# Re-timing the beat schedule for the last gate projection, the C and dt projections and the FFN up projections in a pipelined Mamba + SwiGLU kernel

A Trainium2 kernel in raw Bass, reviewed for correctness before it was run.

## The reference

~~~python
import numpy as np
import jax
import jax.numpy as jnp
def _softmax(x, axis=-1):
    return jax.nn.softmax(x, axis=axis)
def _gelu(x):
    return jax.nn.gelu(x, approximate=True)
def _silu(x):
    return jax.nn.silu(x)
def _sigmoid(x):
    return jax.nn.sigmoid(x)
def _layernorm(x, axis=-1, eps=1e-05):
    m = jnp.mean(x, axis=axis, keepdims=True)
    v = jnp.var(x, axis=axis, keepdims=True)
    return (x - m) / jnp.sqrt(v + eps)
def _scatter_add(tgt, idx, src, axis=0):
    return tgt.at[idx].add(src)
def _segment_sum(src, seg, n):
    return jax.ops.segment_sum(src, seg, n)
kernel_name = 'mk_seq_postln_d1_jaxref_r4_5884d6'
def setup_inputs(seed: int=0):
    np.random.seed(seed)
    _w = jnp.asarray
    def _L0_attn_setup():
        import jax, jax.numpy as jnp
        import numpy as np
        D_MODEL = 256
        N_STATE = 16
        D_INNER = 2 * D_MODEL
        DT_RANK = (D_MODEL + 15) // 16
        K_CONV = 4
        B, L = (1, 256)
        def _causal_dw_conv(x, w, b):
            K = w.shape[1]
            xp = jnp.pad(x, ((0, 0), (K - 1, 0), (0, 0)))
            Lx = x.shape[1]
            out = b
            for k in range(K):
                out = out + xp[:, k:k + Lx, :] * w[:, k]
            return out
        def _selective_scan(u, delta, A, Bm, Cm, D):
            dA = jnp.exp(delta[..., None] * A)
            dBu = delta[..., None] * Bm[:, :, None, :] * u[..., None]
            dA_t = jnp.moveaxis(dA, 1, 0)
            dBu_t = jnp.moveaxis(dBu, 1, 0)
            C_t = jnp.moveaxis(Cm, 1, 0)
            def step(h, inp):
                dA_i, dBu_i, C_i = inp
                h = dA_i * h + dBu_i
                y = jnp.einsum('bdn,bn->bd', h, C_i)
                return (h, y)
            h0 = jnp.zeros(u.shape[:1] + A.shape, dtype=u.dtype)
            _, ys = jax.lax.scan(step, h0, (dA_t, dBu_t, C_t))
            y = jnp.moveaxis(ys, 0, 1)
            return y + u * D
        key = jax.random.key(seed)
        ks = jax.random.split(key, 9)
        s = lambda fan_in: 1.0 / np.sqrt(fan_in)
        x = jax.random.normal(ks[0], (B, L, D_MODEL), dtype=jnp.float32)
        W_in = jax.random.normal(ks[1], (D_MODEL, 2 * D_INNER), dtype=jnp.float32) * s(D_MODEL)
        conv_w = jax.random.normal(ks[2], (D_INNER, K_CONV), dtype=jnp.float32) * s(K_CONV)
        conv_b = jnp.zeros((D_INNER,), dtype=jnp.float32)
        W_x = jax.random.normal(ks[3], (D_INNER, DT_RANK + 2 * N_STATE), dtype=jnp.float32) * s(D_INNER)
        W_dt = jax.random.normal(ks[4], (DT_RANK, D_INNER), dtype=jnp.float32) * s(DT_RANK)
        b_dt = jax.random.normal(ks[5], (D_INNER,), dtype=jnp.float32) * 0.01
        A_log = jnp.log(jnp.broadcast_to(jnp.arange(1, N_STATE + 1, dtype=jnp.float32), (D_INNER, N_STATE)))
        D = jnp.ones((D_INNER,), dtype=jnp.float32)
        W_out = jax.random.normal(ks[6], (D_INNER, D_MODEL), dtype=jnp.float32) * s(D_INNER)
        return {'x': x, 'W_in': W_in, 'conv_w': conv_w, 'conv_b': conv_b, 'W_x': W_x, 'W_dt': W_dt, 'b_dt': b_dt, 'A_log': A_log, 'D': D, 'W_out': W_out}
    _L0_attn_in = _L0_attn_setup()
    def _L0_ffn_setup():
        import jax, jax.numpy as jnp
        import numpy as np
        DIM = 256
        HIDDEN = 768
        SCALE = 1.0 / 127.0
        def _dequant(w_int, dtype):
            return w_int.astype(dtype) * jnp.asarray(SCALE, dtype)
        key = jax.random.key(seed)
        k_x, k_g, k_u, k_d = jax.random.split(key, 4)
        x = jax.random.normal(k_x, (4, 512, DIM), dtype=jnp.float32)
        w_gate = jax.random.randint(k_g, (HIDDEN, DIM), -127, 128, dtype=jnp.int32)
        w_up = jax.random.randint(k_u, (HIDDEN, DIM), -127, 128, dtype=jnp.int32)
        w_down = jax.random.randint(k_d, (DIM, HIDDEN), -127, 128, dtype=jnp.int32)
        return {'x': x, 'w_gate': w_gate, 'w_up': w_up, 'w_down': w_down}
    _L0_ffn_in = _L0_ffn_setup()
    _d = {'L0_attn_x': _L0_attn_in['x'], 'L0_attn_W_in': _L0_attn_in['W_in'], 'L0_attn_conv_w': _L0_attn_in['conv_w'], 'L0_attn_conv_b': _L0_attn_in['conv_b'], 'L0_attn_W_x': _L0_attn_in['W_x'], 'L0_attn_W_dt': _L0_attn_in['W_dt'], 'L0_attn_b_dt': _L0_attn_in['b_dt'], 'L0_attn_A_log': _L0_attn_in['A_log'], 'L0_attn_D': _L0_attn_in['D'], 'L0_attn_W_out': _L0_attn_in['W_out'], 'L0_ffn_w_gate': _L0_ffn_in['w_gate'], 'L0_ffn_w_up': _L0_ffn_in['w_up'], 'L0_ffn_w_down': _L0_ffn_in['w_down']}
    _x0 = _d['L0_attn_x']
    _d['L0_attn_x'] = jax.random.normal(jax.random.fold_in(jax.random.key(seed), 1), (4, 2048, 256), dtype=_x0.dtype)
    del _x0
    return _d
def reference(L0_attn_x, L0_attn_W_in, L0_attn_conv_w, L0_attn_conv_b, L0_attn_W_x, L0_attn_W_dt, L0_attn_b_dt, L0_attn_A_log, L0_attn_D, L0_attn_W_out, L0_ffn_w_gate, L0_ffn_w_up, L0_ffn_w_down):
    def _L0_attn_ref(x, W_in, conv_w, conv_b, W_x, W_dt, b_dt, A_log, D, W_out):
        import jax, jax.numpy as jnp
        import numpy as np
        D_MODEL = 256
        N_STATE = 16
        D_INNER = 2 * D_MODEL
        DT_RANK = (D_MODEL + 15) // 16
        K_CONV = 4
        B, L = (1, 256)
        def _causal_dw_conv(x, w, b):
            K = w.shape[1]
            xp = jnp.pad(x, ((0, 0), (K - 1, 0), (0, 0)))
            Lx = x.shape[1]
            out = b
            for k in range(K):
                out = out + xp[:, k:k + Lx, :] * w[:, k]
            return out
        def _selective_scan(u, delta, A, Bm, Cm, D):
            dA = jnp.exp(delta[..., None] * A)
            dBu = delta[..., None] * Bm[:, :, None, :] * u[..., None]
            dA_t = jnp.moveaxis(dA, 1, 0)
            dBu_t = jnp.moveaxis(dBu, 1, 0)
            C_t = jnp.moveaxis(Cm, 1, 0)
            def step(h, inp):
                dA_i, dBu_i, C_i = inp
                h = dA_i * h + dBu_i
                y = jnp.einsum('bdn,bn->bd', h, C_i)
                return (h, y)
            h0 = jnp.zeros(u.shape[:1] + A.shape, dtype=u.dtype)
            _, ys = jax.lax.scan(step, h0, (dA_t, dBu_t, C_t))
            y = jnp.moveaxis(ys, 0, 1)
            return y + u * D
        silu = jax.nn.silu
        x_and_res = x @ W_in
        x_in, res = jnp.split(x_and_res, 2, axis=-1)
        x_conv = silu(_causal_dw_conv(x_in, conv_w, conv_b))
        x_dbl = x_conv @ W_x
        dt, Bm, Cm = jnp.split(x_dbl, [DT_RANK, DT_RANK + N_STATE], axis=-1)
        delta = jax.nn.softplus(dt @ W_dt + b_dt)
        A = -jnp.exp(A_log)
        y = _selective_scan(x_conv, delta, A, Bm, Cm, D)
        return y * silu(res) @ W_out
    def _L0_ffn_ref(x, w_gate, w_up, w_down):
        import jax, jax.numpy as jnp
        import numpy as np
        DIM = 256
        HIDDEN = 768
        SCALE = 1.0 / 127.0
        def _dequant(w_int, dtype):
            return w_int.astype(dtype) * jnp.asarray(SCALE, dtype)
        wg = _dequant(w_gate, x.dtype)
        wu = _dequant(w_up, x.dtype)
        wd = _dequant(w_down, x.dtype)
        gate = jnp.einsum('bsd,hd->bsh', x, wg)
        up = jnp.einsum('bsd,hd->bsh', x, wu)
        h = jax.nn.silu(gate) * up
        return jnp.einsum('bsh,dh->bsd', h, wd)
    x = L0_attn_x
    x = _layernorm(x + _L0_attn_ref(x, L0_attn_W_in, L0_attn_conv_w, L0_attn_conv_b, L0_attn_W_x, L0_attn_W_dt, L0_attn_b_dt, L0_attn_A_log, L0_attn_D, L0_attn_W_out), axis=-1)
    x = _layernorm(x + _L0_ffn_ref(x, L0_ffn_w_gate, L0_ffn_w_up, L0_ffn_w_down), axis=-1)
    return x
_drawn_inputs = setup_inputs
def setup_inputs(seed=0):
    import zlib
    import numpy as np
    out = dict(_drawn_inputs(seed))
    spreads = {'L0_attn_conv_b': (0.0, 0.1), 'L0_attn_D': (1.0, 0.2)}
    factors = {'L0_attn_b_dt': 8.0}
    for name, (base, spread) in spreads.items():
        noise = np.random.default_rng([zlib.crc32(name.encode()), seed]).standard_normal(out[name].shape)
        drawn = base * np.exp(spread * noise) if base else spread * noise
        out[name] = jnp.asarray(drawn.astype(out[name].dtype))
    for name, factor in factors.items():
        out[name] = (out[name] * factor).astype(out[name].dtype)
    return out
~~~

## The kernel before

This version failed with a data race:

~~~text
RaceCondition: Single-core race (core 0)
WRITE(xt_s) without proper synchronization with prior op READ(xt_s) which is PE instruction #302, but this WRITE is only synchronized with PE instructions through #292. The current op is SDMA packets on HWDGE queue of SP (qSPDynamicHW) engines 0,1,2,3,4,5,6,7,8,9,10,11,12,13,14,15 (#28 on engine 0).
Prior Instruction I-735 :  PE Matmult wait:S[delta_ready]>=5 out=[dt.float32@fill2_set:[[512, 128], [1, 512]]] in=[dt.float32@xt_s_set:[[1024, 128], [1, 512]], dt.float32@win_s_set+896:[[2048, 128], [1, 128]]] start_tensor_calc=True stop_tensor_calc=False tile_size=(128, 128) tile_position=(0, 0) 
Current Instruction I-93 :  SP DMACopy wait:S[dbu_ready]>=56 out=[dt.float32@xt_s_set:[[1024, 128], [512, 2], [1, 512]]] in=[dt.float32@x_t_set+1024:[[8192, 128], [1048576, 2], [1, 512]]] queue=qSPDynamicHW mode=Copy oob_is_err=True cce_op=AluOpType.bypass single_packet=False ant_dge_precooked=True  update:S[xt_loaded]+=16
~~~

~~~python
from contextlib import ExitStack
import concourse.bass as bass
from concourse import mybir
F32 = mybir.dt.float32
I32 = mybir.dt.int32
ALU = mybir.AluOpType
ACT = mybir.ActivationFunctionType
P = 128
T = 512
TT = T // P
KCONV = 4
HALO = KCONV - 1
LN_EPS = 1e-5
W_SCALE = 1.0 / 127.0
EXP_SET = "natural_log_exp_and_others"
SILU_SET = "silu_and_others"
FILL_AT = {"xin0": (0, 0), "xin1": (1, 2), "yt0": (4,), "yt1": (5,), "yt2": (6,), "xin2": (6, 7), "yt3": (7,),
           "xin3": (8, 8), "conv0": (9, 10, 10, 11), "conv1": (12, 12, 13, 14), "o0": (14, 14, 15, 15),
           "o1": (15, 16, 16, 16), "o2": (16, 17, 17, 17), "o3": (18, 18, 18, 18), "conv2": (19, 19, 20, 21),
           "conv3": (21, 22, 23, 23), "x1t0": (24,), "x1t1": (24,), "res0": (24, 25), "gate0": (26, 26),
           "gate1": (27, 28), "gate2": (28, 29), "gate3": (30, 30), "gate4": (31, 32), "gate5": (32, 33),
           "res1": (34, 34), "res2": (35, 36), "dtb": (36, 37, 38, 38), "ct": (39, 39, 39, 39), "dt0": (40,),
           "up0": (40, 41), "up1": (42, 42), "up2": (43, 44), "dt1": (44,), "up3": (45, 46), "up4": (46, 47),
           "up5": (48, 48), "dt2": (49,), "res3": (50, 50), "down0": (51, 51, 51, 52, 52, 52), "dt3": (53,),
           "down1": (53, 53, 54, 54, 54, 55), "down2": (55, 55, 55, 56, 56, 56), "down3": (57, 57, 57, 57, 58, 58)}
FILLS = list(FILL_AT)
FRONT = ("xin", "conv", "res", "dtb", "ct", "dt")
F_FILLS = [name for name in FILLS if name.rstrip("0123456789") in FRONT]
K_FILLS = [name for name in FILLS if name not in F_FILLS]
NF, NK = len(F_FILLS), len(K_FILLS)
F_AT = {name: n for n, name in enumerate(F_FILLS)}
K_AT = {name: n for n, name in enumerate(K_FILLS)}
FILL_BANKS, HT_BANKS = 3, 3
TURN_AT = (0, 0, 1, 2)
ACT_LAG, DVE_LAG, POOL_LAG = 3, 1, 5
def filled(names, beat, lag):
    return [name for name in names if FILL_AT[name][-1] == beat - lag]
STATS1 = FILL_AT["o3"][-1] + DVE_LAG
RSTD1, SHIFT1, NORM1 = STATS1 + ACT_LAG, STATS1 + 2, STATS1 + 2 + ACT_LAG
STATS2 = FILL_AT["down3"][-1] + DVE_LAG
RSTD2, SHIFT2, NORM2 = STATS2 + 1, STATS2 + 2, STATS2 + 3
SILU_U = FILL_AT["conv3"][-1] + ACT_LAG
SILU_G = FILL_AT["gate5"][-1] + ACT_LAG
SILU_Z = FILL_AT["res3"][-1] + ACT_LAG
AHEAD = 4
SILUS = sorted((SILU_U, SILU_Z, SILU_G))
DT_LAG = 3
GATE_Y = [FILL_AT[f"yt{m}"][-1] + DVE_LAG + POOL_LAG for m in range(4)]
TIMES_U = [min(60 + m, FILL_AT[f"dt{m}"][-1] + DT_LAG + POOL_LAG) for m in range(4)]
assert NORM2 < 64 and all(b - a > AHEAD + 1 for a, b in zip(SILUS, SILUS[1:]))
assert max(FILL_AT[f"dt{m}"][-1] for m in range(4)) + DT_LAG < 64
def mamba_swiglu(nc, x, x_t, w_in, conv_w, conv_b, w_x, w_dt, b_dt, a_log, d_skip, w_out, w_gate_t, w_up_t,
                 w_down_t, out):
    rows, DM = x.shape
    DI = w_out.shape[0]
    NS = a_log.shape[1]
    R = w_dt.shape[0]
    HID = w_down_t.shape[0]
    SEQ = 2048
    NCH = rows // T
    PER_SEQ = SEQ // T
    KK, DB, HB = DM // P, DI // P, HID // P
    NH = NS * DB
    NHT = NS * TT
    PIECE = 2
    NB = NS // PIECE
    assert NH == NHT and DB == TT == 4 and KK == 2 and HB == 6 and NS == 16 and R == 16
    DBU = 4
    x_flat = x.rearrange("r d -> (r d)")
    out_flat = out.rearrange("r d -> (r d)")
    xt_v = x_t.rearrange("(k p) s -> p k s", p=P)
    b_rows = nc.dram_tensor("b_rows", [NS, T], F32, kind="Internal").ap()
    with ExitStack() as ctx:
        def sb(name, shape, dt=F32):
            return ctx.enter_context(nc.sbuf_tensor(name, shape, dt))
        def bank(name):
            return ctx.enter_context(nc.psum_tensor(name, [P, T], F32))
        def sem(name):
            return ctx.enter_context(nc.semaphore(name))
        win_s = sb("win_s", [P, KK, 2 * DI])
        wx_s = sb("wx_s", [P, DB, 48])
        wc_s = sb("wc_s", [P, DB, NS])
        wdt_s = sb("wdt_s", [R + 1, DI])
        wout_s = sb("wout_s", [P, DB, DM])
        wg_s = sb("wg_s", [P, KK, HID])
        wu_s = sb("wu_s", [P, KK, HID])
        wd_s = sb("wd_s", [P, HB, DM])
        convw_s = sb("convw_s", [P, DB, KCONV])
        convb_s = sb("convb_s", [P, DB])
        a_s = sb("a_s", [P, DB, NS])
        d_s = sb("d_s", [P, DB])
        diag = sb("diag", [P, DB, KCONV, P])
        ident = sb("ident", [P, P])
        eps_s = sb("eps_s", [P, 1])
        xt_s = sb("xt_s", [P, KK, T])
        xin = sb("xin", [P, DB, HALO + T + HALO])
        u = sb("u", [P, 2, DB, T])
        z = sb("z", [P, 2, DB, T])
        delta = sb("delta", [P, 2, DB, T])
        du = sb("du", [P, 2, DB, T])
        xd = sb("xd", [48, T])
        ct = sb("ct", [P, 2, TT, NS])
        brep = sb("brep", [P, 2, PIECE, T])
        dbu = sb("dbu", [P, DBU, T])
        da_ahead = sb("da_ahead", [P, AHEAD, T])
        h = sb("h", [P, 2, DB, T])
        carry = sb("carry", [P, 2, NS, DB])
        acc = sb("acc", [P, 2, TT, DI])
        kb = sb("kb", [P, HB, T])
        xr = sb("xr", [P, 2, TT, DM])
        x1t = sb("x1t", [P, KK, T])
        bn = sb("bn", [P, TT, 6])
        mean_gap, mean2, sq = sb("mean_gap", [P, TT]), sb("mean2", [P, TT]), sb("sq", [P, TT])
        rstd = sb("rstd", [P, TT])
        nmr = sb("nmr", [P, TT])
        da = [bank(f"da{n}") for n in range(2)]
        ht = [bank(f"ht{n}") for n in range(HT_BANKS)]
        fill_banks = [bank(f"fill{n}") for n in range(FILL_BANKS)]
        win_loaded, conv_loaded, w_loaded = sem("win_loaded"), sem("conv_loaded"), sem("w_loaded")
        ident_zero, ident_ready, tiles_set = sem("ident_zero"), sem("ident_ready"), sem("tiles_set")
        diag_ready, a_exp, a_ready, w_ready = sem("diag_ready"), sem("a_exp"), sem("a_ready"), sem("w_ready")
        da_ready, dbu_ready, h_ready = sem("da_ready"), sem("dbu_ready"), sem("h_ready")
        ht_ready, acc_done = sem("ht_ready"), sem("acc_done")
        carry_saved, carry_reset = sem("carry_saved"), sem("carry_reset")
        xt_loaded, fp_ready, xin_ready = sem("xt_loaded"), sem("fp_ready"), sem("xin_ready")
        res_raw, conv_raw, u_ready, z_ready = sem("res_raw"), sem("conv_raw"), sem("u_ready"), sem("z_ready")
        xd_ready, ct_ready, softplus_step = sem("xd_ready"), sem("ct_ready"), sem("softplus_step")
        delta_ready, du_ready, b_written = sem("delta_ready"), sem("du_ready"), sem("b_written")
        b_loaded = [sem(f"b_loaded{n}") for n in range(2)]
        xr_loaded = [sem(f"xr_loaded{n}") for n in range(2)]
        kp_ready, skip_done = sem("kp_ready"), sem("skip_done")
        y_ready, res1_done, x1t_ready = sem("y_ready"), sem("res1_done"), sem("x1t_ready")
        gate_raw, gate_ready, hid_ready = sem("gate_raw"), sem("gate_ready"), sem("hid_ready")
        res2_done, bn_done, stats_ready = sem("res2_done"), sem("bn_done"), sem("stats_ready")
        stats_step = sem("stats_step")
        rstd_step, nmr_ready, x1_ready = sem("rstd_step"), sem("nmr_ready"), sem("x1_ready")
        o_ready, out_stored = sem("o_ready"), sem("out_stored")
        block = ctx.enter_context(nc.Block())
        def after(eng, semaphore, value):
            if not isinstance(value, int) or value > 0:
                eng.wait_ge(semaphore, value)
        def fill_bank(name):
            return fill_banks[FILLS.index(name) % FILL_BANKS]
        def ahead(beat):
            for start in SILUS:
                if start < beat <= start + AHEAD:
                    return beat - start - 1
            return None
        def steps(eng, step):
            step(0, 0, None)
            with eng.Fori(0, (NCH - 2) // 2) as j:
                step(2 * j + 1, 1, j)
                step(2 * j + 2, 0, j)
            step(NCH - 1, 1, None)
        @block.sync
        def _(sp):
            def load_xt(token):
                sp.dma_start(xt_s[:, :, :], xt_v[:, :, bass.ds(token, T)]).then_inc(xt_loaded, 16)
            def tokens(flat, start):
                return flat[bass.ds(start, T * DM)].rearrange("(t p d) -> p t d", p=P, t=TT)
            def load_x(c, par):
                sp.dma_start(xr[:, par, :, :], tokens(x_flat, c * (T * DM))).then_inc(xr_loaded[par], 16)
            def write_b(c):
                for half in range(2):
                    after(sp, b_loaded[half], 8 * NB * c)
                after(sp, xd_ready, 2 * c + 2)
                sp.dma_start(b_rows, xd[32:32 + NS, :]).then_inc(b_written, 16)
            def spread_b(c, p, later=0):
                if p == 0:
                    after(sp, b_written, c * 16 + 16 * (later + 1))
                else:
                    after(sp, dbu_ready, c * NH + (later * NH + (p - 1) * PIECE * DB))
                sp.dma_start(brep[:, p % 2, :, :],
                             b_rows[p * PIECE:(p + 1) * PIECE, :].partition_broadcast(P)).then_inc(b_loaded[p % 2], 16)
            load_xt(0)
            sp.dma_start(win_s[:, :, :], w_in.rearrange("(k p) n -> p k n", p=P)).then_inc(win_loaded, 16)
            sp.dma_start(convw_s[:, :, :], conv_w.rearrange("(m p) k -> p m k", p=P)).then_inc(conv_loaded, 16)
            sp.dma_start(convb_s[:, :], conv_b).then_inc(conv_loaded, 16)
            w_x_v = w_x.rearrange("(m p) n -> p m n", p=P)
            sp.dma_start(wx_s[:, :, 0:R], w_x_v[:, :, 0:R]).then_inc(w_loaded, 16)
            sp.dma_start(wx_s[:, :, 32:32 + NS], w_x_v[:, :, R:R + NS]).then_inc(w_loaded, 16)
            sp.dma_start(wc_s[:, :, :], w_x_v[:, :, R + NS:R + 2 * NS]).then_inc(w_loaded, 16)
            sp.dma_start(wdt_s[0:R, :], w_dt).then_inc(w_loaded, 16)
            sp.dma_start(wdt_s[R:R + 1, :], b_dt.rearrange("(a n) -> a n", a=1)).then_inc(w_loaded, 16)
            sp.dma_start(a_s[:, :, :], a_log.rearrange("(m p) n -> p m n", p=P)).then_inc(w_loaded, 16)
            sp.dma_start(d_s[:, :], d_skip).then_inc(w_loaded, 16)
            sp.dma_start(wout_s[:, :, :], w_out.rearrange("(m p) n -> p m n", p=P)).then_inc(w_loaded, 16)
            for tile, w in ((wg_s, w_gate_t), (wu_s, w_up_t), (wd_s, w_down_t)):
                sp.dma_start(tile[:, :, :].bitcast(I32), w.rearrange("(k p) n -> p k n", p=P)).then_inc(w_loaded, 16)
            load_x(0, 0)
            load_x(1, 1)
            after(sp, fp_ready, F_AT["res3"] + 1)
            load_xt(T)
            write_b(0)
            spread_b(0, 0)
            spread_b(0, 1)
            def step(i, par, j):
                first, last = [isinstance(i, int) and i == c for c in (0, NCH - 1)]
                for p in range(2, NB):
                    spread_b(i, p)
                if not last:
                    write_b(i + 1)
                    after(sp, dbu_ready, i * NH + (NB - 1) * PIECE * DB)
                    load_xt((i + 2) % NCH * T)
                    spread_b(i, 0, 1)
                    spread_b(i, 1, 1)
                if not first:
                    sp.wait_ge(o_ready, TT * i)
                    sp.dma_start(tokens(out_flat, (i - 1) * (T * DM)), xr[:, 1 - par, :, :]).then_inc(out_stored, 16)
                if not first and not last:
                    sp.wait_ge(out_stored, 16 * i)
                    load_x(i + 1, 1 - par)
            steps(sp, step)
            after(sp, o_ready, TT * NCH)
            sp.dma_start(tokens(out_flat, (NCH - 1) * T * DM), xr[:, (NCH - 1) % 2, :, :]).then_inc(out_stored, 16)
            sp.wait_ge(xt_loaded, 16 * (NCH + 1))
            sp.wait_ge(out_stored, 16 * NCH)
            sp.wait_ge(b_written, 16 * NCH)
        @block.tensor
        def _(pe):
            taken = {}
            for m in range(4):
                taken[f"xin{m}"] = (xin_ready, DB + 1, m + 2)
                taken[f"conv{m}"] = (conv_raw, DB, m + 1)
                taken[f"res{m}"] = (res_raw, DB, m + 1)
                taken[f"dt{m}"] = (delta_ready, DB, m + 1)
                taken[f"yt{m}"] = (skip_done, DB, m + 1)
                taken[f"o{m}"] = (res1_done, TT, m + 1)
                taken[f"down{m}"] = (res2_done, TT, TT + m + 1)
            taken["dtb"] = (xd_ready, 2, 2)
            taken["ct"] = (ct_ready, 1, 1)
            for k in range(KK):
                taken[f"x1t{k}"] = (x1t_ready, KK, k + 1)
            for m in range(HB):
                taken[f"gate{m}"] = (gate_raw, HB, m + 1)
                taken[f"up{m}"] = (hid_ready, HB, m + 1)
            def wait_bank(i, name):
                n, back_by, seen = FILLS.index(name), 0, False
                while True:
                    n -= FILL_BANKS
                    if n < 0:
                        n = max(k for k in range(len(FILLS)) if (k - n) % FILL_BANKS == 0)
                        back_by += 1
                        if isinstance(i, int) and i - back_by < -1:
                            return
                    front = FILLS[n] in F_FILLS
                    later = (1 if front else -1) - back_by
                    if isinstance(i, int) and not 0 <= i + later < NCH or not front and seen:
                        continue
                    s, per, count = taken[FILLS[n]]
                    pe.wait_ge(s, i * per + (later * per + count))
                    if front or not back_by:
                        return
                    seen = True
            def in_proj(c, name, m, k):
                if k == 0:
                    pe.wait_ge(xt_loaded, 16 * (c + 1))
                    wait_bank(c - 1, name)
                mm = nc.tensor.matmul(fill_bank(name)[:, :], win_s[:, k, m * P:(m + 1) * P], xt_s[:, k, :],
                                      start=(k == 0), stop=(k == KK - 1))
                if k == KK - 1:
                    mm.then_inc(fp_ready, 1)
            def conv(c, name, m, k):
                if k == 0:
                    pe.wait_ge(xin_ready, c * (DB + 1) + m + 2)
                    wait_bank(c - 1, name)
                mm = nc.tensor.matmul(fill_bank(name)[:, :], diag[:, m, k, :], xin[:, m, k:k + T],
                                      start=(k == 0), stop=(k == KCONV - 1))
                if k == KCONV - 1:
                    mm.then_inc(fp_ready, 1)
            def dt_b(c, par, m):
                if m == 0:
                    pe.wait_ge(u_ready, c + 1)
                    wait_bank(c - 1, "dtb")
                mm = nc.tensor.matmul(fill_bank("dtb")[0:48, :], wx_s[:, m, :], u[:, par, m, :],
                                      start=(m == 0), stop=(m == DB - 1))
                if m == DB - 1:
                    mm.then_inc(fp_ready, 1)
            def c_rows(c, par, t):
                if t == 0:
                    wait_bank(c - 1, "ct")
                for m in range(DB):
                    mm = nc.tensor.matmul(fill_bank("ct")[:, t * NS:(t + 1) * NS], u[:, par, m, t * P:(t + 1) * P],
                                          wc_s[:, m, :], start=(m == 0), stop=(m == DB - 1))
                if t == TT - 1:
                    mm.then_inc(fp_ready, 1)
            def dt_proj(c, name, m):
                pe.wait_ge(xd_ready, 2 * c + 1)
                wait_bank(c - 1, name)
                nc.tensor.matmul(fill_bank(name)[:, :], wdt_s[:, m * P:(m + 1) * P], xd[0:R + 1, :],
                                 start=True, stop=True).then_inc(fp_ready, 1)
            def turn_sum(c, name, par, m):
                pe.wait_ge(acc_done, (c + 1) * NHT)
                wait_bank(c + 1, name)
                for t in range(TT):
                    mm = nc.tensor.transpose(fill_bank(name)[:, t * P:(t + 1) * P],
                                             acc[:, par, t, m * P:(m + 1) * P], ident[:, :])
                mm.then_inc(kp_ready, 1)
            def out_proj(c, name, t, m):
                if m == 0:
                    pe.wait_ge(y_ready, (c + 1) * DB)
                    wait_bank(c + 1, name)
                mm = nc.tensor.matmul(fill_bank(name)[:, 0:DM], kb[:, m, t * P:(t + 1) * P], wout_s[:, m, :],
                                      start=(m == 0), stop=(m == DB - 1))
                if m == DB - 1:
                    mm.then_inc(kp_ready, 1)
            def turn_x1(c, name, par, k):
                pe.wait_ge(x1_ready, (c + 1) * TT)
                wait_bank(c + 1, name)
                for t in range(TT):
                    mm = nc.tensor.transpose(fill_bank(name)[:, t * P:(t + 1) * P],
                                             xr[:, par, t, k * P:(k + 1) * P], ident[:, :])
                mm.then_inc(kp_ready, 1)
            def hidden(c, name, w, n, k):
                if k == 0:
                    pe.wait_ge(x1t_ready, (c + 1) * KK)
                    wait_bank(c + 1, name)
                mm = nc.tensor.matmul(fill_bank(name)[:, :], w[:, k, n * P:(n + 1) * P], x1t[:, k, :],
                                      start=(k == 0), stop=(k == KK - 1))
                if k == KK - 1:
                    mm.then_inc(kp_ready, 1)
            def down(c, name, t, n):
                if n == 0:
                    pe.wait_ge(hid_ready, (c + 1) * HB)
                    wait_bank(c + 1, name)
                mm = nc.tensor.matmul(fill_bank(name)[:, 0:DM], kb[:, n, t * P:(t + 1) * P], wd_s[:, n, :],
                                      start=(n == 0), stop=(n == HB - 1))
                if n == HB - 1:
                    mm.then_inc(kp_ready, 1)
            def fill(i, par, beat, front, back):
                for name, beats in FILL_AT.items():
                    if not (front if name in F_FILLS else back):
                        continue
                    kind, n = name.rstrip("0123456789"), int(name[-1]) if name[-1].isdigit() else 0
                    for part, at in enumerate(beats):
                        if at != beat:
                            continue
                        if kind == "xin":
                            in_proj(i + 1, name, n, part)
                        elif kind == "res":
                            in_proj(i + 1, name, DB + n, part)
                        elif kind == "conv":
                            conv(i + 1, name, n, part)
                        elif kind == "dtb":
                            dt_b(i + 1, par, part)
                        elif kind == "ct":
                            c_rows(i + 1, par, part)
                        elif kind == "dt":
                            dt_proj(i + 1, name, n)
                        elif kind == "yt":
                            turn_sum(i - 1, name, par, n)
                        elif kind == "o":
                            out_proj(i - 1, name, n, part)
                        elif kind == "x1t":
                            turn_x1(i - 1, name, par, n)
                        elif kind == "gate":
                            hidden(i - 1, name, wg_s, n, part)
                        elif kind == "up":
                            hidden(i - 1, name, wu_s, n, part)
                        else:
                            down(i - 1, name, n, part)
            def turn(i, q):
                n, t = q // TT, q % TT
                pe.wait_ge(h_ready, i * NH + (n + 1) * DB)
                after(pe, acc_done, i * NHT + ht_before(q) + 1)
                for m in range(DB):
                    mm = nc.tensor.transpose(ht[q % HT_BANKS][:, m * P:(m + 1) * P],
                                             h[:, n % 2, m, t * P:(t + 1) * P], ident[:, :])
                mm.then_inc(ht_ready, 1)
            def ht_before(q):
                return q - HT_BANKS if q >= HT_BANKS else max(p for p in range(NHT) if (p - q) % HT_BANKS == 0) - NHT
            def turns(i, beat):
                n = beat // TT - 1
                for t in range(TT):
                    if TURN_AT[t] == beat % TT:
                        turn(i - 1 if n < 0 else i, (NS - 1 if n < 0 else n) * TT + t)
            pe.wait_ge(win_loaded, 16)
            pe.wait_ge(ident_ready, 1)
            pe.wait_ge(diag_ready, DB * KCONV)
            pe.wait_ge(w_ready, 3)
            for beat in range(NH):
                fill(-1, 0, beat, True, False)
            def step(i, par, j):
                first, last = [isinstance(i, int) and i == c for c in (0, NCH - 1)]
                for beat in range(NH):
                    if not first or beat >= DB:
                        turns(i, beat)
                    fill(i, 1 - par, beat, not last, not first)
            steps(pe, step)
            for beat in range(NH):
                if beat < DB:
                    turns(NCH, beat)
                fill(NCH, (NCH - 1) % 2, beat, False, True)
        @block.scalar
        def _(act):
            def copy(dst, src):
                return nc.scalar.activation(dst, src, ACT.Copy)
            def front(c, par, beat, j):
                if beat == 0:
                    start = T + HALO * (j % 2) if j is not None and par == 0 else T
                    after(act, xin_ready, c * (DB + 1))
                    copy(xin[:, :, 0:HALO], xin[:, :, bass.ds(start, HALO)]).then_inc(xin_ready, 1)
                for name in filled(F_FILLS, beat, ACT_LAG):
                    m = int(name[-1]) if name[-1].isdigit() else 0
                    b = fill_bank(name)
                    act.wait_ge(fp_ready, c * NF + F_AT[name] + 1)
                    if name[:3] == "xin":
                        act.wait_ge(xin_ready, c * (DB + 1) + 1)
                        copy(xin[:, m, HALO:HALO + T], b[:, :]).then_inc(xin_ready, 1)
                    elif name[:3] == "res":
                        after(act, y_ready, (c - 2) * DB + m + 1)
                        copy(z[:, par, m, :], b[:, :]).then_inc(res_raw, 1)
                    elif name[:4] == "conv":
                        after(act, skip_done, (c - 2) * DB + m + 1)
                        nc.scalar.activation(u[:, par, m, :], b[:, :], ACT.Identity,
                                             bias=convb_s[:, m:m + 1]).then_inc(conv_raw, 1)
                    elif name == "dtb":
                        after(act, b_written, 16 * c)
                        copy(xd[0:R, :], b[0:R, :]).then_inc(xd_ready, 1)
                        copy(xd[32:32 + NS, :], b[32:32 + NS, :]).then_inc(xd_ready, 1)
                    elif name == "ct":
                        copy(ct[:, par, :, :], b[:, 0:TT * NS].rearrange("p (t n) -> p t n", n=NS))\
                            .then_inc(ct_ready, 1)
                    else:
                        d = delta[:, par, m, :]
                        done = (c * DB + m) * 3
                        nc.scalar.activation(d, b[:, :], ACT.Abs).then_inc(softplus_step, 1)
                        act.wait_ge(softplus_step, done + 1)
                        nc.scalar.activation(d, d, ACT.Exp, scale=-1.0).then_inc(softplus_step, 1)
                        act.wait_ge(softplus_step, done + 2)
                        nc.scalar.activation(d, d, ACT.Ln, bias=1.0).then_inc(softplus_step, 1)
            def silu_u(c, par):
                nc.scalar.preload_act_table_set(SILU_SET)
                act.wait_ge(conv_raw, (c + 1) * DB)
                nc.scalar.activation(u[:, par, :, :], u[:, par, :, :], ACT.Silu).then_inc(u_ready, 1)
                nc.scalar.preload_act_table_set(EXP_SET)
            def silu_g(c):
                nc.scalar.preload_act_table_set(SILU_SET)
                act.wait_ge(gate_raw, (c + 1) * HB)
                nc.scalar.activation(kb[:, :, :], kb[:, :, :], ACT.Silu).then_inc(gate_ready, 1)
                nc.scalar.preload_act_table_set(EXP_SET)
            def silu_z(c, par):
                nc.scalar.preload_act_table_set(SILU_SET)
                act.wait_ge(res_raw, (c + 1) * DB)
                nc.scalar.activation(z[:, par, :, :], z[:, par, :, :], ACT.Silu).then_inc(z_ready, 1)
                nc.scalar.preload_act_table_set(EXP_SET)
            def reciprocal_std(c, which):
                if which:
                    act.wait_ge(x1_ready, TT * (c + 1))
                elif isinstance(c, int):
                    after(act, o_ready, TT * c)
                act.wait_ge(stats_ready, 2 * c + which + 1)
                nc.scalar.activation(rstd[:, :], sq[:, :], ACT.Ln, bias=eps_s[:, 0:1], scale=1.0 / DM).then_inc(rstd_step, 1)
                act.wait_ge(rstd_step, 2 * (2 * c + which) + 1)
                nc.scalar.activation(rstd[:, :], rstd[:, :], ACT.Exp, scale=-0.5).then_inc(rstd_step, 1)
            def normalise(c, par, which, done):
                act.wait_ge(nmr_ready, 2 * c + which + 1)
                for t in range(TT):
                    nc.scalar.activation(xr[:, par, t, :], xr[:, par, t, :], ACT.Identity, bias=nmr[:, t:t + 1],
                                         scale=rstd[:, t:t + 1]).then_inc(done, 1)
            def back(c, par, beat):
                for name in filled(K_FILLS, beat, ACT_LAG):
                    n = int(name[-1])
                    b = fill_bank(name)
                    if name[:3] == "x1t":
                        act.wait_ge(kp_ready, c * NK + K_AT[name] + 1)
                        copy(x1t[:, n, :], b[:, :]).then_inc(x1t_ready, 1)
                    elif name[:4] == "gate":
                        act.wait_ge(kp_ready, c * NK + K_AT[name] + 1)
                        copy(kb[:, n, :], b[:, :]).then_inc(gate_raw, 1)
                for which, (rstd_at, norm_at, done) in enumerate(((RSTD1, NORM1, x1_ready), (RSTD2, NORM2, o_ready))):
                    if beat == rstd_at:
                        reciprocal_std(c, which)
                    if beat == norm_at:
                        normalise(c, par, which, done)
            def exp(i, par, beat):
                n, m = beat // DB, beat % DB
                if n == 0:
                    act.wait_ge(delta_ready, i * DB + m + 1)
                slot = ahead(beat)
                if slot is None:
                    dst, used = da[beat % 2], beat - 2
                    while ahead(used) is not None:
                        used -= 2
                else:
                    dst = da_ahead[:, slot, :]
                    window = SILUS.index(beat - slot - 1)
                    used = (SILUS[window - 1] - (0 if window else NH)) + 1 + slot
                after(act, h_ready, i * NH + used + 1)
                nc.scalar.activation(dst[:, :], delta[:, par, m, :], ACT.Exp, scale=a_s[:, m, n:n + 1])\
                    .then_inc(da_ready, 1)
            nc.scalar.preload_act_table_set(EXP_SET)
            act.wait_ge(w_loaded, 16 * 11)
            nc.scalar.activation(a_s[:, :, :], a_s[:, :, :], ACT.Exp).then_inc(a_exp, 1)
            act.wait_ge(conv_loaded, 32)
            act.wait_ge(tiles_set, 5)
            for beat in range(NH):
                front(0, 0, beat, None)
                if beat == SILU_U:
                    silu_u(0, 0)
                if beat == SILU_Z:
                    silu_z(0, 0)
            act.wait_ge(a_ready, 1)
            def step(i, par, j):
                first, last = [isinstance(i, int) and i == c for c in (0, NCH - 1)]
                for beat in range(NH):
                    if ahead(beat) is None:
                        exp(i, par, beat)
                    if not first:
                        back(i - 1, 1 - par, beat)
                    if not last:
                        front(i + 1, 1 - par, beat, j)
                    if beat in SILUS:
                        for b in range(beat + 1, beat + 1 + AHEAD):
                            exp(i, par, b)
                    if beat == SILU_U and not last:
                        silu_u(i + 1, 1 - par)
                    if beat == SILU_Z and not last:
                        silu_z(i + 1, 1 - par)
                    if beat == SILU_G and not first:
                        silu_g(i - 1)
            steps(act, step)
            for beat in range(NH):
                back(NCH - 1, (NCH - 1) % 2, beat)
                if beat == SILU_G:
                    silu_g(NCH - 1)
        @block.gpsimd
        def _(pool):
            nc.gpsimd.memset(ident[:, :], 0.0).then_inc(ident_zero, 1)
            pool.wait_ge(ident_zero, 1)
            nc.gpsimd.affine_select(out=ident[:, :], in_=ident[:, :], compare_op=ALU.not_equal, fill=1.0, base=0,
                                    pattern=[[-1, P]], channel_multiplier=1).then_inc(ident_ready, 1)
            def times_u(c, par, m):
                if m == 0:
                    pool.wait_ge(u_ready, c + 1)
                pool.wait_ge(delta_ready, c * DB + m + 1)
                nc.gpsimd.tensor_tensor(du[:, par, m, :], delta[:, par, m, :], u[:, par, m, :], ALU.mult)\
                    .then_inc(du_ready, 1)
            def gate_y(c, par, m):
                if m == 0:
                    pool.wait_ge(z_ready, c + 1)
                pool.wait_ge(skip_done, c * DB + m + 1)
                nc.gpsimd.tensor_tensor(kb[:, m, :], kb[:, m, :], z[:, par, m, :], ALU.mult).then_inc(y_ready, 1)
            def times_b(i, par, beat):
                n, m = beat // DB, beat % DB
                if n == 0:
                    pool.wait_ge(du_ready, i * DB + m + 1)
                if n % PIECE == 0 and m == 0:
                    piece = n // PIECE
                    pool.wait_ge(b_loaded[piece % 2], 8 * NB * i + 16 * (piece // 2 + 1))
                after(pool, h_ready, i * NH + beat + 1 - DBU)
                nc.gpsimd.tensor_tensor(dbu[:, beat % DBU, :], du[:, par, m, :],
                                        brep[:, n // PIECE % 2, n % PIECE, :], ALU.mult).then_inc(dbu_ready, 1)
            for m in range(DB):
                times_u(0, 0, m)
            def step(i, par, j):
                first, last = [isinstance(i, int) and i == c for c in (0, NCH - 1)]
                for beat in range(NH):
                    times_b(i, par, beat)
                    if not first and beat in GATE_Y:
                        gate_y(i - 1, 1 - par, GATE_Y.index(beat))
                    if not last and beat in TIMES_U:
                        times_u(i + 1, 1 - par, TIMES_U.index(beat))
            steps(pool, step)
            for m in range(DB):
                gate_y(NCH - 1, (NCH - 1) % 2, m)
        @block.vector
        def _(dve):
            def front(c, par, beat):
                for name in filled(F_FILLS, beat, DT_LAG):
                    if name[:2] == "dt" and name != "dtb":
                        n, m = F_AT[name], int(name[-1])
                        dve.wait_ge(fp_ready, c * NF + n + 1)
                        dve.wait_ge(softplus_step, (c * DB + m + 1) * 3)
                        d = delta[:, par, m, :]
                        nc.vector.scalar_tensor_tensor(out=d, in0=fill_bank(name)[:, :], scalar=0.0, in1=d, op0=ALU.max,
                                                       op1=ALU.add).then_inc(delta_ready, 1)
            def residual(c, par, name, done):
                n, t = K_AT[name], int(name[-1])
                dve.wait_ge(kp_ready, c * NK + n + 1)
                nc.vector.tensor_tensor(xr[:, par, t, :], fill_bank(name)[:, 0:DM], xr[:, par, t, :], ALU.add)\
                    .then_inc(done, 1)
            def statistics(c, par, which, done):
                if which:
                    dve.wait_ge(nmr_ready, 2 * c + 1)
                for t in range(TT):
                    dve.wait_ge(done, (c + which) * TT + t + 1)
                    nc.vector.bn_stats(bn[:, t, :], xr[:, par, t, :]).then_inc(bn_done, 1)
                base = 4 * (2 * c + which)
                dve.wait_ge(bn_done, base + TT)
                nc.vector.tensor_tensor(mean_gap[:, :], bn[:, :, 1], bn[:, :, 4], ALU.subtract).then_inc(stats_step, 1)
                nc.vector.tensor_tensor(mean2[:, :], bn[:, :, 1], bn[:, :, 4], ALU.add).then_inc(stats_step, 1)
                nc.vector.tensor_tensor(sq[:, :], bn[:, :, 2], bn[:, :, 5], ALU.add).then_inc(stats_step, 1)
                dve.wait_ge(stats_step, base + 1)
                nc.vector.scalar_tensor_tensor(out=mean_gap[:, :], in0=mean_gap[:, :], scalar=DM / 4.0,
                                               in1=mean_gap[:, :], op0=ALU.mult, op1=ALU.mult).then_inc(stats_step, 1)
                dve.wait_ge(stats_step, base + 4)
                nc.vector.tensor_tensor(sq[:, :], sq[:, :], mean_gap[:, :], ALU.add).then_inc(stats_ready, 1)
            def shift(c, which):
                dve.wait_ge(rstd_step, 2 * (2 * c + which + 1))
                nc.vector.scalar_tensor_tensor(out=nmr[:, :], in0=mean2[:, :], scalar=-0.5, in1=rstd[:, :],
                                               op0=ALU.mult, op1=ALU.mult).then_inc(nmr_ready, 1)
            def back(c, par, beat):
                for name in filled(K_FILLS, beat, DVE_LAG):
                    n, m = K_AT[name], int(name[-1])
                    if name[:2] == "yt":
                        dve.wait_ge(kp_ready, c * NK + n + 1)
                        nc.vector.scalar_tensor_tensor(out=kb[:, m, :], in0=u[:, par, m, :], scalar=d_s[:, m:m + 1],
                                                       in1=fill_bank(name)[:, :], op0=ALU.mult, op1=ALU.add)\
                            .then_inc(skip_done, 1)
                    elif name[:2] == "up":
                        dve.wait_ge(gate_ready, c + 1)
                        dve.wait_ge(kp_ready, c * NK + n + 1)
                        nc.vector.tensor_tensor(kb[:, m, :], fill_bank(name)[:, :], kb[:, m, :], ALU.mult)\
                            .then_inc(hid_ready, 1)
                    elif name[0] == "o":
                        if m == 0:
                            dve.wait_ge(xr_loaded[par], 8 * (c - par) + 16)
                        residual(c, par, name, res1_done)
                    elif name[:4] == "down":
                        residual(c, par, name, res2_done)
                if beat == STATS1:
                    statistics(c, par, 0, res1_done)
                if beat == SHIFT1:
                    shift(c, 0)
                if beat == STATS2:
                    statistics(c, par, 1, res2_done)
                if beat == SHIFT2:
                    shift(c, 1)
            def scan(i, beat):
                n, m = beat // DB, beat % DB
                slot = ahead(beat)
                dve.wait_ge(da_ready, i * NH + beat + 1)
                dve.wait_ge(dbu_ready, i * NH + beat + 1)
                after(dve, ht_ready, i * NHT + (n - 1) * TT)
                after(dve, carry_saved, i * NS + n - 1)
                nc.vector.tensor_tensor_scan(h[:, n % 2, m, :], da[beat % 2][:, :] if slot is None
                                             else da_ahead[:, slot, :], dbu[:, beat % DBU, :],
                                             carry[:, 1, n, m:m + 1], ALU.mult, ALU.add).then_inc(h_ready, 1)
            def save_carry(i, n):
                dve.wait_ge(h_ready, i * NH + (n + 1) * DB)
                nc.vector.tensor_copy(carry[:, 1, n, :], h[:, n % 2, :, T - 1]).then_inc(carry_saved, 1)
            def sum_states(i, par, q):
                n, t = q // TT, q % TT
                g = i * NHT + q
                dve.wait_ge(ht_ready, g + 1)
                c_col = ct[:, par, t, n:n + 1]
                if n == 0:
                    dve.wait_ge(ct_ready, i + 1)
                    ins = nc.vector.tensor_scalar(acc[:, par, t, :], ht[q % HT_BANKS][:, :], c_col, None, ALU.mult)
                else:
                    dve.wait_ge(acc_done, g + 1 - TT)
                    ins = nc.vector.scalar_tensor_tensor(out=acc[:, par, t, :], in0=ht[q % HT_BANKS][:, :], scalar=c_col,
                                                         in1=acc[:, par, t, :], op0=ALU.mult, op1=ALU.add)
                ins.then_inc(acc_done, 1)
            nc.vector.memset(carry[:, :, :, :], 0.0).then_inc(tiles_set, 1)
            nc.vector.memset(xin[:, :, T:T + 2 * HALO], 0.0).then_inc(tiles_set, 1)
            nc.vector.memset(xd[0:32, :], 1.0).then_inc(tiles_set, 1)
            nc.vector.memset(wx_s[:, :, R:32], 0.0).then_inc(tiles_set, 1)
            nc.vector.memset(eps_s[:, :], LN_EPS).then_inc(tiles_set, 1)
            nc.vector.memset(bn[:, :, :], 0.0).then_inc(res2_done, TT)
            dve.wait_ge(res2_done, TT)
            dve.wait_ge(tiles_set, 5)
            dve.wait_ge(ident_ready, 1)
            dve.wait_ge(conv_loaded, 32)
            for m in range(DB):
                for k in range(KCONV):
                    nc.vector.tensor_scalar(diag[:, m, k, :], ident[:, :], convw_s[:, m, k:k + 1], None, ALU.mult)\
                        .then_inc(diag_ready, 1)
            dve.wait_ge(w_loaded, 16 * 11)
            for w in (wg_s, wu_s, wd_s):
                nc.vector.tensor_scalar(w[:, :, :], w[:, :, :].bitcast(I32), W_SCALE, None, ALU.mult)\
                    .then_inc(w_ready, 1)
            dve.wait_ge(a_exp, 1)
            nc.vector.tensor_scalar(a_s[:, :, :], a_s[:, :, :], -1.0, None, ALU.mult).then_inc(a_ready, 1)
            for beat in range(NH):
                front(0, 0, beat)
            def step(i, par, j):
                first = isinstance(i, int) and i == 0
                if not first:
                    save_carry(i - 1, NS - 1)
                if j is not None and par == 0:
                    dve.wait_ge(carry_saved, i * NS)
                    nc.vector.tensor_copy(carry[:, 1, :, :], carry[:, bass.ds((j + 1) % 2, 1), :, :])\
                        .then_inc(carry_reset, 1)
                    dve.wait_ge(carry_reset, j + 1)
                for beat in range(NH):
                    scan(i, beat)
                    if beat >= DB and beat % DB == 1:
                        save_carry(i, beat // DB - 1)
                    if beat > DB:
                        sum_states(i, par, beat - DB - 1)
                    elif not first:
                        sum_states(i - 1, 1 - par, NHT - DB - 1 + beat)
                    if not first:
                        back(i - 1, 1 - par, beat)
                    if not isinstance(i, int) or i < NCH - 1:
                        front(i + 1, 1 - par, beat)
            steps(dve, step)
            for q in range(NHT - DB - 1, NHT):
                sum_states(NCH - 1, (NCH - 1) % 2, q)
            for beat in range(NH):
                back(NCH - 1, (NCH - 1) % 2, beat)
def kernel(L0_attn_x, L0_attn_W_in, L0_attn_conv_w, L0_attn_conv_b, L0_attn_W_x, L0_attn_W_dt, L0_attn_b_dt,
           L0_attn_A_log, L0_attn_D, L0_attn_W_out, L0_ffn_w_gate, L0_ffn_w_up, L0_ffn_w_down):
    import numpy as np
    import concourse.bacc as bacc
    from concourse import mybir as mb
    from concourse.bass_utils import run_bass_kernel_spmd
    x = np.ascontiguousarray(L0_attn_x)
    rows = x.reshape(-1, x.shape[-1])
    arrays = {
        "x": rows, "x_t": np.ascontiguousarray(rows.T),
        "w_in": L0_attn_W_in, "conv_w": L0_attn_conv_w, "conv_b": np.asarray(L0_attn_conv_b).reshape(-1, P).T, "w_x": L0_attn_W_x,
        "w_dt": L0_attn_W_dt, "b_dt": L0_attn_b_dt, "a_log": L0_attn_A_log, "d_skip": np.asarray(L0_attn_D).reshape(-1, P).T,
        "w_out": L0_attn_W_out,
        "w_gate_t": np.asarray(L0_ffn_w_gate).T, "w_up_t": np.asarray(L0_ffn_w_up).T,
        "w_down_t": np.asarray(L0_ffn_w_down).T,
    }
    arrays = {name: np.ascontiguousarray(a) for name, a in arrays.items()}
    nc = bacc.Bacc("TRN2", target_bir_lowering=False, num_devices=1)
    args = [nc.dram_tensor(name, a.shape, mb.dt.from_np(a.dtype), kind="ExternalInput").ap()
            for name, a in arrays.items()]
    out = nc.dram_tensor("out", rows.shape, mb.dt.from_np(rows.dtype), kind="ExternalOutput").ap()
    mamba_swiglu(nc, *args, out)
    result = run_bass_kernel_spmd(nc, [arrays], core_ids=[0])
    return result.results[0]["out"].reshape(x.shape)
~~~

## The change

The kernel streams sixteen 512-token chunks through a Mamba block, a layer norm, a SwiGLU and a second layer norm, with the tensor-engine side work placed beat by beat around the scan. The change moves the last reader of `xt_s`, `res3`, from beat 50 to beats 39–40. The next chunk's `load_xt`, released by `dbu_ready`, then falls well after it. `ct`, `dt0` to `dt2` and `up0` to `up5` shift by one or two beats to make room, and banks, table switches and waits are derived again from the table.

~~~diff
--- before.py
+++ after.py
@@ -18,11 +18,11 @@
            "xin3": (8, 8), "conv0": (9, 10, 10, 11), "conv1": (12, 12, 13, 14), "o0": (14, 14, 15, 15),
            "o1": (15, 16, 16, 16), "o2": (16, 17, 17, 17), "o3": (18, 18, 18, 18), "conv2": (19, 19, 20, 21),
            "conv3": (21, 22, 23, 23), "x1t0": (24,), "x1t1": (24,), "res0": (24, 25), "gate0": (26, 26),
            "gate1": (27, 28), "gate2": (28, 29), "gate3": (30, 30), "gate4": (31, 32), "gate5": (32, 33),
-           "res1": (34, 34), "res2": (35, 36), "dtb": (36, 37, 38, 38), "ct": (39, 39, 39, 39), "dt0": (40,),
-           "up0": (40, 41), "up1": (42, 42), "up2": (43, 44), "dt1": (44,), "up3": (45, 46), "up4": (46, 47),
-           "up5": (48, 48), "dt2": (49,), "res3": (50, 50), "down0": (51, 51, 51, 52, 52, 52), "dt3": (53,),
+           "res1": (34, 34), "res2": (35, 36), "dtb": (36, 37, 38, 38), "res3": (39, 40), "ct": (40, 40, 40, 41),
+           "dt0": (41,), "up0": (42, 42), "up1": (43, 44), "up2": (44, 45), "dt1": (46,), "up3": (46, 47),
+           "up4": (48, 48), "up5": (49, 50), "dt2": (50,), "down0": (51, 51, 51, 52, 52, 52), "dt3": (53,),
            "down1": (53, 53, 54, 54, 54, 55), "down2": (55, 55, 55, 56, 56, 56), "down3": (57, 57, 57, 57, 58, 58)}
 FILLS = list(FILL_AT)
 FRONT = ("xin", "conv", "res", "dtb", "ct", "dt")
 F_FILLS = [name for name in FILLS if name.rstrip("0123456789") in FRONT]
~~~

## The check

The check is the build for the chip, then a run in the instruction-level simulator with its race detector on. The run must end, and the outputs must be finite and agree with the reference within bounds. The ways it can end:

A. it passes
B. a data race: two accesses to the same memory (SBUF, PSUM or DRAM) that nothing orders, a PSUM bank conflict among them
C. a semaphore race: a wait that different increments can meet, or an increment or clear that is not ordered with a wait and can change what the wait sees
D. deadlock or hang: instructions wait on each other for ever, whether the build finds the cycle, the simulator stops, or the run times out
E. NaN or inf turns up in an output or on the way
F. wrong values: finite, but they differ from the reference by more than the check allows
G. a read of memory that was never written or still holds another tile's data, or an access out of bounds
H. the build refuses the kernel: no space, an operand or instruction that the hardware rules do not allow, or a check of the builder such as low-precision accumulation
I. the chip stops the program with an error

## The review, before the run

**xt_s, the reported race.** SP writes it in `load_xt((i + 2) % NCH * T)` after `dbu_ready >= 64i + 56`.
- Pool beat 55 waits for `h_ready >= 64i + 52`, so DVE has run scan 51 and everything before it in its program.
- That includes `sum_states` at beat 50 (q=45), whose transposes PE issued at beat 48.
- The old message agrees. From the last transpose of q=45 (#292), PE runs four transposes of q=46, `dt2`, four of q=47, then `res3` as #302.
- `res3` now ends at beat 40, eight beats inside the ordered range, and no later fill reads `xt_s`.
- The prologue load waits for `F_AT["res3"] + 1` = 13, and all eight `xin`/`res` fills are among those 13.

**Fill order and counters.** The 44 names still stand in the order in which PE starts and finishes them. Beat 40 runs `res3` part 1 then `ct`, beat 41 `ct` then `dt0`, beat 46 `dt1` then `up3`, beat 50 `up5` then `dt2`. `F_AT`, `K_AT`, `fp_ready` and `kp_ready` therefore agree.

**Fill banks (index mod 3).** New reuse pairs: `up0` after `res3`, `up1` after `ct`, `up2` after `dt0`, `dt1` after `up0`, `up5` after `dt1`, `dt2` after `up3`, `down1` after `dt2`, `dt3` after `up5`, `down3` after `dt3`. `wait_bank` takes the semaphore of the true last reader. When back fills are absent (prologue, step 0) it skips to `res3` for `dt1` and `ct` for `dt2`. In the tail it skips front fills: `up0` goes back to `gate3`, `up2` to `gate5`. For i=1 the wrapped `down` wait is m+1, met by the initial `res2_done` of 4.

**Deadlock, the least trusted place (beats 42–53).**
- PE 42 (`up0`) waits for ACT 43. ACT needs scan 41, which needs PE turns only to beat 38.
- PE 43 (`up1`) waits for `ct` at ACT 44. The exps for 44–47 need `h_ready` only to 64i+41.
- PE 44 (`up2`) waits for DVE 44. That needs turns to beat 42 and `up0`, both done.
- PE 49 (`up5`) waits for DVE 49. That needs the turn at beat 48 and `up4`, both done.
- PE 51 (`down0`) needs all six `hid_ready`, the last at DVE 51. That needs turns to 49 and `up5` at beat 50.
- PE 53 (`down1`) waits for `dt2` at DVE 53. That needs the turn at 52 and `down0`, both done.
- PE 57 (`down3`) waits for DVE 56, which needs turns to 54 and `down1`.

No wait closes a cycle.

**SILU windows.** `SILUS` is now 26, 36, 43; gaps 10 and 7 pass the assertion. Beats 44–47 use `da_ahead`, last used by 37–40. Beats 48 and 49 fall back to 42 and 43 for the `da` banks. ACT 43 copies `res3` before `silu_z`, which waits for `res_raw`.

**Pool.** `TIMES_U` becomes 49, 54, 58, 61, distinct; the deltas are ready at DVE 44, 49, 53, 56.

**Other buffers, safe.**
- `z`: `y_ready` of chunk c-2. `u`: `skip_done`.
- `ct`: DVE finishes chunk i-1 at beat 4, ACT overwrites at 44.
- `xd`: `b_written` and `fp_ready`. `b_rows`: `b_loaded` at 64c.
- `brep`: `dbu_ready` covers piece p-2. `kb`, `x1t`: `kp_ready`.
- `xr`: `o_ready`, then `out_stored`. `carry`, `h`: `carry_saved`, `ht_ready`.

**Counts.** `xt_loaded` is 17 loads against 16*(NCH+1); `w_loaded` is 11 loads; each `b_loaded` half has one load in flight.

**Numerics and set-up.** The softplus split, the bn_stats merge (DM/4 = 64), the halo and the carry reset at chunks 4, 8, 12 are right and unchanged. No shape or operand changed. The remaining doubt is that the failed run stopped in step 0, before any back-half work ran.

Chances: A 0.86, B 0.05, C 0.01, D 0.03, E 0.01, F 0.02, G 0.01, H 0.005, I 0.005.

Forecast: A.

## The result

The version passed the check.

## Why

**`xt_s`: SP writes it, PE reads it.** The earlier failure decides this place. Its load reads `x_t_set+1024` and waits for `dbu_ready` at 56. With `load_xt((i + 2) % NCH * T)` and 64i + 56, both values give step 0.

The PE numbers can be counted if each matmul or transpose is one instruction:
- The prologue has 56.
- The turns up to q=45 add 184.
- The step 0 fills before that point in the old table add 52, giving #292.

Four transposes of q=46, `dt2` and four of q=47 then lead to #302, the first matmul of the old `res3`.

The chain behind #292 is as follows. Pool beat 55 waits for `h_ready` at 52, so scan 51 is done. DVE runs `sum_states` at beat 50 (q=45) before scan 51, and that waits for the turn PE issues at beat 48.

In the new table `"res3": (39, 40)` puts its last matmul at #244 by the same count, while the chain reaches #294. ACT gives a second chain: it waits for `res3` at beat 43, before it issues the exp of beat 51. PE's `step` calls `turns` before `fill`, so the fills of beat 48 follow that beat's turns. A `res3` that ended at beat 48 or later would therefore still race in step 0.

**Counts follow the listing.** `F_AT` is the position among the front fills as `FILL_AT` lists them, and PE must finish those fills in that order. The entry was moved as well as re-timed, so `res3` is the 13th front fill and `ct` the 14th. Had it kept its old place with the new beats, `ct` would be given a count of 13, and the 13th increment would be made by `res3`. PE would stop before that: in the prologue `wait_bank` would make `res3` at beat 39 wait for the `delta_ready` of `dt0`, which PE issues only at beat 41 (not run).

**Fill banks.** The fills from `ct` to `dt2` each move on by one bank, and `wait_bank` derives each wait from the same list:
- `up0` follows `res3`, which ACT copies at beat 43.
- `up1` follows `ct`, copied at ACT 44.
- `up2` follows `dt0`, read last at DVE 44.
- `dt1` follows `up0` (DVE 43), `up3` follows `up1` (DVE 45), `up4` follows `up2` (DVE 46).
- `up5` follows `dt1` (DVE 49), and `dt2` follows `up3` (DVE 48).

None of these readers needs a turn that PE issues after its own wait. Of these pairs, `up0` after `res3` is new; the others followed each other in the old listing too, in another bank. The other new pairs are `res3` after `res1`, `ct` after `res2`, `dt0` after `dtb`, `down0` after `up4`, `dt3` after `up5` and `down1` after `dt2`.

**`down0`.** It waits for all six `hid_ready`. `up5` now ends at beat 50 and DVE uses it at 51, so PE may stall at beat 51 but not for ever. If the last matmul of `up5` stood after `down0` in PE order, PE would wait at `down0` for a product it had not yet issued (not run).

**Activation windows.** `SILU_Z` becomes 43, seven beats after `SILU_G`. Beats 44 to 47 use `da_ahead`, last used by beats 37 to 40, and `exp` waits for those scans. Had `res3` ended at beat 38, the gap would be 5 and the assertion `b - a > AHEAD + 1` would refuse the table.

**Not settled.** No run moves `res3` alone, so the pass does not show which other shifts were needed. The old run stopped at its first race and says nothing of later steps. The pass covers the new table only; stall lengths are not shown.

## On a chip

Nothing shown ran on a chip. The PSUM page of the Trainium skill says two engines on one bank and quadrant at the same time raise an error and spoil data; here the code's semaphores on each `fill`, `da` and `ht` bank are meant to prevent that, as the simulator accepted. The accuracy of the activation tables on silicon is not shown by this pass either.

## The review in hindsight

The forecast was right. The deciding step was to trace the load's wait back through Pool beat 55, scan 51 and `sum_states` of q=45 to the PE turn at beat 48, and then to match that with the old message's #292 and #302. This gave the reported race one exact cause and showed that `res3` at beats 39–40 lies inside the ordered range.

Three places were thinner than they read. Of the nine "New reuse pairs", six stood in the old listing too: `up1` after `ct`, `up2` after `dt0`, `dt1` after `up0`, `up5` after `dt1`, `dt2` after `up3` and `down3` after `dt3`. Four new pairs were not named: `res3` after `res1`, `ct` after `res2`, `dt0` after `dtb` and `down0` after `up4`. "No wait closes a cycle" was written after tracing the bank waits of `up0`, `up1`, `up2`, `up5`, `down1` and `down3`, and the `hid_ready` wait of `down0`. The waits of `up3` and `up4` were not traced, and `dt1`, `dt2` and `dt3` were only listed as reuse pairs. They are met, at DVE 45, 46, 43, 48 and 51.

"Eight beats inside the ordered range" is the distance to the certifying turn. Since fills follow turns within a beat, the last safe beat is 47, so the slack is seven beats.

## What to carry to other kernels

When a race report gives two instruction numbers, count the stream between them: that finds the exact instruction the existing wait certifies and shows how far a reader must move. A wait on one engine's counter orders another engine's read only up to the last point that some chain of waits behind it reaches. In a table-driven schedule, check that moving an entry keeps the listing in issue order, because bank assignment and semaphore counts are taken from the listing, and then re-trace every bank that changed hands.
